# A change to a kernel

A Trainium2 kernel in raw Bass. Each change is traced through the code before it is run; then its result is given, and at the end why.

## The inputs

From the reference program:

~~~python
kernel_name = 'mk_gnn_preln_d4_gnn_r32_2cb539'
~~~

The reference program's inputs, by name, type and shape:

~~~text
x: float32 [3125, 128]
src: int32 [50000]
dst: int32 [50000]
edge_weight: float32 [50000]
L0_gnn_weight: float32 [128, 128]
L0_gnn_bias: float32 [128]
L1_gnn_Wl: float32 [128, 128]
L1_gnn_bl: float32 [128]
L1_gnn_Wr: float32 [128, 128]
L1_gnn_br: float32 [128]
L2_gnn_gat_W0: float32 [8, 128, 16]
L2_gnn_gat_a0_src: float32 [8, 16]
L2_gnn_gat_a0_dst: float32 [8, 16]
L2_gnn_gat_W1: float32 [8, 128, 128]
L2_gnn_gat_a1_src: float32 [8, 128]
L2_gnn_gat_a1_dst: float32 [8, 128]
L2_gnn_gcn_W0: float32 [128, 128]
L2_gnn_gcn_W1: float32 [128, 128]
L3_gnn_t: float32 [10, 128]
L3_gnn_init_weight: float32 [1, 128, 128]
L3_gnn_root_weight: float32 [1, 1, 128, 128]
L3_gnn_bias: float32 [1, 1, 1, 128]
~~~

## The kernel

This version passes the check below. Parts that the changes do not touch are left out, as marked.

~~~python
from contextlib import ExitStack
import concourse.bass as bass
from concourse import mybir
F32, BF16 = mybir.dt.float32, mybir.dt.bfloat16
F32R = mybir.dt.float32r
I32, U32, I16 = mybir.dt.int32, mybir.dt.uint32, mybir.dt.int16
ALU = mybir.AluOpType
ACT = mybir.ActivationFunctionType
AX_X = mybir.AxisListType.X
AX_XY = mybir.AxisListType.XY
P = 128
D = 128
# ... lines 13 to 16 left out
NC = 392
WIN = 16
H = 8
BC = 8
NBATCH = NC // BC
BIG = 1e30
STEPS = 10
GUARD = 5000
# ... lines 25 to 32 left out
        self.sem, self.n = sem, 0
# ... lines 34 to 41 left out
        self.sem, self.base = sem, base
# ... lines 43 to 46 left out
        self.sem, self.end = sem, 0
# ... lines 48 to 50 left out
class Windows:
    def __init__(self, e, table, tag, most=N):
        self.e, self.table, self.tag, self.most, self.regs, self.v = e, table, tag, most, [], []
    def load(self, c0):
        self.free()
        e = self.e
        self.c0 = c0
        self.regs = [e.alloc_register(f"{self.tag}_{c0}_{k}") for k in range(BC)]
        e.reg_load(self.regs, self.table[0:1, c0:c0 + BC])
# ... lines 60 to 64 left out
    def rows(self, table, c):
        return table[bass.ds(self.v[c - self.c0], WIN), :]
    def column(self, ap, c):
        return ap[:, :, bass.ds(self.v[c - self.c0], 1)]
    def of(self, ap, c):
        v = self.v[c - self.c0]
        if len(ap.shape) == 3:
            return ap[:, :, bass.ds(v, WIN)]
        return ap[:, bass.ds(v, WIN)]
# ... lines 74 to 91 left out
def build(nc, a, out):
    ctx = ExitStack()
    with ctx:
        sem = lambda name: ctx.enter_context(nc.semaphore(name))
        arena_at = -(-nc.sbuf_base // 64) * 64
        arena = ctx.enter_context(nc.sbuf_tensor("arena", [P, WORDS], F32))
# ... lines 98 to 135 left out
        iota_w = keep.get([WIN])
# ... lines 137 to 145 left out
        SHARED = keep.get([NC])
# ... lines 147 to 181 left out
        fills_made = sem("fills_made")
        edges_s, edges_d, edges_w = sem("edges_s"), sem("edges_d"), sem("edges_w")
        flat_stored = sem("flat_stored")
# ... lines 185 to 192 left out
        class FirstNorm:
# ... lines 194 to 221 left out
            def rows(self, e):
# ... lines 223 to 225 left out
                for b0, n in groups():
                    for b in range(b0, b0 + n):
                        x = e.activation(self.X[:, b, :], self.X[:, b, :], ACT.Relu, bias=self.shift[:, b:b + 1], scale=self.rs[:, b:b + 1])
                    x.then_inc(self.made.sem, 1)
            def store(self, e):
                for g, (b0, n) in enumerate(groups()):
                    e.wait_ge(self.made.sem, self.made.at(g + 1))
                    e.dma_start(blocks(h_table)[:, b0:b0 + n, :], self.X[:, b0:b0 + n, :]).then_inc(norm_stored, 16)
        def block_end(b):
            return NC if b == NB - 1 else (b + 1) * P // 8 + 6
        def setup():
            scratch = Space(at, keep_end)
            ti = scratch.get([WIN], I32)
            tq = scratch.get([1], I32)
            s0 = Space(at, scratch.word)
            raw = {k: s0.get([T, P], F32 if k == "w" else I32) for k in "sdw"}
            sf, df, rf = s0.get([T, P]), s0.get([T, P]), s0.get([T, P])
            FB = s0.get([NC])
            gtile = s0.get([2], I32)
            bad = s0.get([8])
            cmp = s0.get([T, P])
            ends, ends_i, behind = s0.get([NB - 1]), s0.get([NB - 1], I32), s0.get([NB - 1])
            step = s0.get([NC])
            norm = FirstNorm(s0.word)
            fills = {"s": N, "d": N, "w": 0.0}
            full = E // P
            nf = full - (T - 1) * P
            nr = NC - (T - 1) * P
            turns = [(v, o, t, min(P, NC - t * P)) for v, o in ((sf, SRC), (rf, REL), (raw["w"], WT)) for t in range(T)]
            def pool(e):
                pool_own.do(e.memset(wide, 0.0))
                pool_own.settle(e)
                e.affine_select(out=wide, in_=wide, compare_op=ALU.not_equal, fill=1.0, base=P,
                                pattern=[[-1, 3 * P]], channel_multiplier=1)
                e.memset(ones, 1.0)
                e.memset(onesb, 1.0)
                e.iota(ti, [[1, WIN]], base=0, channel_multiplier=0)
                e.iota(ends_i, [[P, NB - 1]], base=P, channel_multiplier=0)
                e.iota(tq, [[0, 1]], base=0, channel_multiplier=1).then_inc(const_made, 1)
# ... lines 265 to 271 stand in the diff
                e.dma_start(raw[k][0:nf, T - 1, :], v[(T - 1) * P * P:full * P].rearrange("(p e) -> p e", e=P)).then_inc(z, 16)
                e.dma_start(raw[k][nf:nf + 1, T - 1, 0:E - full * P], v[full * P:E].rearrange("(p e) -> p e", p=1)).then_inc(z, 16)
            def act(e):
                e.wait_ge(fills_made, 1)
                load(e, "d", edges_d)
                norm.load(e)
                norm.rows(e)
            def sp(e):
                e.wait_ge(fills_made, 1)
                load(e, "s", edges_s)
# ... lines 282 to 293 stand in the diff
                e.wait_ge(rel_made, 1)
                e.wait_ge(edges_w, 48)
                for j, (v, o, t, n) in enumerate(turns):
                    if j >= 4:
                        e.wait_ge(table_copied, j - 3)
                    e.transpose(banks[:, j % 4, 0:n], v[0:n, t, :], ident[0:n, 0:n]).then_inc(turned_edges, 1)
                for t in range(T):
                    n = min(P, NC - t * P)
                    x = e.matmul(banks[:, 4, t * P:t * P + n], df[0:n, t, 0:1].broadcast_to([n, P]), ident[0:n, 0:n], start=True, stop=True)
                x.then_inc(turned_edges, 1)
                e.wait_ge(bad_counted, 1)
                e.matmul(banks[:, 5, 0:1], ones, bad[:, 7:8], start=True, stop=True).then_inc(flag_summed, 1)
            def dve(e):
                do, settle = dve_own.do, lambda: dve_own.settle(e)
                e.wait_ge(const_made, 1)
                do(e.tensor_copy(identb, ident))
                do(e.tensor_copy(iota_w, ti))
                do(e.tensor_copy(ends, ends_i))
                do(e.tensor_single_scalar(tq, tq, 4, ALU.logical_shift_right))
                do(e.tensor_tensor(add_parts, ident[0:27, 0:9], ident[0:27, 9:18], ALU.add))
                settle()
                do(e.tensor_copy(win_row, tq))
                settle()
                do(e.tensor_scalar(slot_mask, iota_w[:, 0:BC], win_row, None, ALU.is_equal))
                do(e.tensor_tensor(add_parts, add_parts, ident[0:27, 18:27], ALU.add))
                e.wait_ge(edges_s, 48)
                do(e.tensor_copy(sf, raw["s"]))
                e.wait_ge(edges_d, 48)
                do(e.tensor_copy(df, raw["d"]))
                settle()
                for t in range(T - 1):
                    e.tensor_scalar(rf[:, t, :], df[:, t, :], df[:, t, 0:1], None, ALU.subtract)
                e.tensor_scalar(rf[:, T - 1, :], df[:, T - 1, :], df[:, T - 1, 0:1], None, ALU.subtract).then_inc(rel_made, 1)
                norm.variances(e)
                for j, (v, o, t, n) in enumerate(turns):
                    e.wait_ge(turned_edges, j + 1)
                    e.tensor_copy(o[:, t * P:t * P + n], banks[:, j % 4, 0:n]).then_inc(table_copied, 1)
# ... lines 331 to 338 left out
                do(e.tensor_tensor(step[:, 0:NC - 1], FB[:, 1:NC], FB[:, 0:NC - 1], ALU.subtract))
# ... lines 340 to 342 left out
                do(e.tensor_scalar(cmp, rf, float(WIN), None, ALU.is_ge))
# ... lines 344 to 356 left out
                do(e.tensor_scalar(late, step[:, 0:NC - 1], float(WIN), None, ALU.is_gt))
                settle()
                do(e.tensor_reduce(bad[:, 4:5], late, AX_X, ALU.add))
                do(e.tensor_scalar(bad[:, 5:6], FB[:, 0:1], 0.0, None, ALU.not_equal))
                do(e.tensor_tensor(behind, FB[:, block_end(0):block_end(NB - 2) + 1:P // 8], ends, ALU.is_lt))
                do(e.memset(SHARED, 0.0))
# ... lines 363 to 365 left out
                do(e.tensor_tensor(SHARED[:, 0:NC - 1], REL[:, 0:NC - 1], step[:, 0:NC - 1], ALU.is_equal))
# ... lines 367 to 370 left out
        def setup_done(e):
            e.wait_ge(setup_made, 1)
            e.wait_ge(flat_stored, 192)
        def layer_norm_of():
            return ln_var.use(1), ln_std.use(1)
        def layer_norm_dve(e, ln, X, Y, space):
# ... lines 377 to 389 left out
            for b in range(NB):
                do(e.tensor_scalar(Y[:, b, :], X[:, b, :], mv[:, b, 0:1], rs[:, b:b + 1], ALU.subtract, ALU.mult))
# ... lines 392 to 470 left out
        def layer0_edges(early):
            s2 = Space(at, L0_at)
            R, RX, RBANK = L0_RING, 4, 4
            W1 = WIN + 1
# ... lines 475 to 514 left out
            def sp(e):
# ... lines 516 to 539 left out
                for n in NODES:
# ... lines 541 to 561 left out
                    if saved == MOST and not loaded:
# ... lines 563 to 566 left out
                        for k2 in range(2):
                            stored = 16 * len(range(k2, b + 1, 2))
                            e.wait_ge(l1_x_stored[k2], stored)
                            e.wait_ge(l1_h_stored[k2], stored)
# ... lines 571 to 577 left out
            def dve(e):
# ... lines 579 to 589 left out
                do(e.memset(S[:, :, :, WIN], 0.0))
                do(e.memset(STEP[:, NC - 1:NC], 0))
                do(e.tensor_tensor(STEP[:, 0:NC - 1], FI[:, 1:NC], FI[:, 0:NC - 1], ALU.subtract))
# ... lines 593 to 596 left out
                def marks(g):
                    c0 = g * BC
                    if g >= 2:
                        e.wait_ge(l0_summed, c0 - BC)
                    ready["S"] = do(e.tensor_tensor(S[:, g % 2, :, 0:WIN], iota_w.unsqueeze(1).broadcast_to([P, BC, WIN]),
                                                    REL[:, c0:c0 + BC].unsqueeze(2).broadcast_to([P, BC, WIN]), ALU.is_equal))
                def weigh(g):
                    c0 = g * BC
                    e.wait_ge(own, ready["S"])
                    e.tensor_tensor(S[:, g % 2, :, 0:WIN], S[:, g % 2, :, 0:WIN],
                                    WT[:, c0:c0 + BC].unsqueeze(2).broadcast_to([P, BC, WIN]), ALU.mult).then_inc(l0_spread, 1)
# ... lines 608 to 627 left out
                def normal(n):
# ... lines 629 to 632 left out
                    ready[n.b] = do(e.tensor_scalar(Hh[n.k], X_of(n), mv[n.k][:, 0:1], rs[n.k], ALU.subtract, ALU.mult))
# ... lines 634 to 639 left out
                def low(n):
# ... lines 641 to 643 left out
                    e.tensor_tensor(part_of(n.b, 1), Hh[n.k], part_of(n.b, 0), ALU.subtract).then_inc(l1_split, 1)
# ... lines 645 to 783 left out
            def act(e):
                first, steps = Windows(e, FI, "l0"), Windows(e, STEP, "l0s", WIN)
# ... lines 786 to 789 left out
                for c in range(LAST + 1):
                    if 1 <= c <= NC:
# ... lines 792 to 797 left out
                        e.activation(SH[:, j % 4, :].unsqueeze(2), steps.column(windows_in(j), j), ACT.Copy).then_inc(l0_kept, 1)
                    if 3 <= c < NC + 3:
# ... lines 800 to 805 left out
                        e.activation(first.of(C, j), windows_in(j)[:, 1:, 0:WIN], ACT.Copy, scale=SMALL).then_inc(l0_counted, 1)
                        if j:
                            e.wait_ge(l0_acc, j)
                        e.activation(first.of(ACC0, j), windows_in(j)[:, 0, 0:WIN], ACT.Copy).then_inc(l0_acc, 1)
# ... lines 810 to 813 left out
                    if c in take_at:
# ... lines 815 to 820 left out
                        e.activation(CT[i % 2][:, 0:columns], turned_in(i)[:, 0:columns], ACT.Copy, scale=LARGE,
# ... lines 822 to 908 left out
        def layer1_nodes(begin):
# ... lines 910 to 958 left out
            def act(e):
                begin(e)
                for g, (b0, n) in enumerate(groups()):
# ... lines 962 to 965 left out
                    e.activation(Ht[k][:, 0:n * P], banks[:, 6 + k, 0:n * P], ACT.Copy).then_inc(copied.sem, 1)
# ... lines 967 to 1012 left out
        def layer1_tables(begin, early):
# ... lines 1014 to 1052 left out
            def copy_rows(e, g):
# ... lines 1054 to 1057 left out
                e.activation(Ht[g % 2][:, 0:n * P], banks[:, 6, 0:n * P], ACT.Copy).then_inc(copied.sem, 1)
# ... lines 1059 to 1110 left out
            def act(e):
# ... lines 1112 to 1125 left out
                def normed(g):
# ... lines 1127 to 1130 left out
                    for q in range(n):
                        x = e.activation(H2[k][:, q, :], X_of(g)[:, q, :], ACT.Relu, bias=shift[k][:, q:q + 1], scale=rs[k][:, q:q + 1])
                    x.then_inc(made.sem, 1)
                def copy_made(g):
# ... lines 1135 to 1138 left out
                    e.activation(H2t[g % 2][:, 0:n * P], banks[:, 7, 0:n * P], ACT.Copy).then_inc(n1_copied, 1)
                def tables(g):
                    b0, n = GR[g]
                    for b in range(b0, b0 + n):
                        e.wait_ge(n1_table, b + 1)
                        e.activation(T0[:, b, :], banks[:, 4 + b % 2, 0:ROW], ACT.Copy).then_inc(n1_rows, 1)
# ... lines 1145 to 1223 left out
        def scores(i, turn, Hn, V, ES, space, begin):
# ... lines 1225 to 1253 left out
            def act(e):
                for g, (b0, n) in enumerate(groups()):
                    k = g % 2
                    e.wait_ge(turned.sem, turned.at(g + 1))
                    if g >= 2:
                        e.wait_ge(product.sem, product.at(g - 1))
                    e.activation(Ht[k][:, 0:n * P], banks[:, 6 + k, 0:n * P], ACT.Copy).then_inc(copied.sem, 1)
            def dve(e):
                begin(e)
                e.wait_ge(sc_w, 16 * (turn + 1))
                for j in range(2):
                    e.wait_ge(sc_a, 32 * turn + 16 * (j + 1))
                    dve_own.settle(e)
                    e.tensor_tensor(pr, Wg, av, ALU.mult).then_inc(sc_scaled, 1)
                    e.wait_ge(sc_scaled, 2 * turn + j + 1)
                    x = e.tensor_reduce(V[:, j * H:(j + 1) * H], pr, AX_X, ALU.add)
                    if j:
                        x.then_inc(sc_vec, 1)
                    else:
                        dve_own.do(x)
                for g, (b0, n) in enumerate(groups()):
                    k = g % 2
                    e.wait_ge(product.sem, product.at(g + 1))
                    e.tensor_copy(ES[:, b0:b0 + n, :], banks[:, 4 + k, 0:n * 2 * H].rearrange("p (b s) -> p b s", s=2 * H)).then_inc(added.sem, 1)
            return Stage(sp=sp, act=act, dve=dve, pe=pe, done=done)
        def layer2_tables0(begin):
            H2 = at(keep_end, [NB, D])
            space = Space(at, keep_end + NP)
            V, ES = space.get([2 * H]), space.get([NB, 2 * H])
            inner = scores(0, 0, H2, V, ES, space, begin)
            stored = tables_stored.use(48)
            def sp(e):
                inner.sp(e)
                inner.done(e)
                e.dma_start(blocks(gat0_table)[:, :, 0:D], H2).then_inc(stored.sem, 16)
                e.dma_start(blocks(gat0_table)[:, :, D:D + H], ES[:, :, 0:H]).then_inc(stored.sem, 16)
                e.dma_start(blocks(ed_table[0]), ES[:, :, H:2 * H]).then_inc(stored.sem, 16)
            def done(e):
                e.wait_ge(stored.sem, stored.at(48))
# ... lines 1293 to 1299 stand in the diff
        e2_windows = sem("e2_windows")
        of_windows = [sem(f"e2_windows{k}") for k in range(3)]
        e2_hi, e2_rest, e2_mid, e2_split = (sem(f"e2_{k}") for k in ("hi", "rest", "mid", "split"))
        SLOTS, AFTER, LEAD, PER = 10, 11, 2, 3
        def layer2_edges(i, begin, nodes):
            table, row = value_table if i == 0 else gat1_table, 2 * D + H
            acc, GROUPS = (ACC2, 2) if i == 0 else (ACC, H + 1)
            space = Space(at, node_at)
            RB = 5
            RING = RB * BC
            G = at(ring_at, [RING, row])
            R4, R3, RS, RE, RO = 4, 3, 7, 3, 5
            OH = [space.get([BC, WIN + 1], BF16) for _ in range(RO)]
            OHW = [space.get([BC * WIN], BF16) for _ in range(2)]
            OT = [space.get([P]) for _ in range(2)]
            EDR = [space.get([H]) for _ in range(RE)]
            BD = [space.get([BC, H]) for _ in range(2)]
            DLI = [space.get([P + 2], I32, 64) for _ in range(2)]
            DLF = [space.get([P + 2], parts=64) for _ in range(2)]
            EQ = [space.get([P + 1], parts=64) for _ in range(2)]
            MF, MN = ([space.get([P], parts=64) for _ in range(R3)] for _ in range(2))
            Z = [space.get([64]) for _ in range(2)]
            ZT = [space.get([P], parts=64) for _ in range(R3)]
            FW = space.get([P], parts=64)
            ML = [space.get([P], parts=64) for _ in range(R4)]
            MM = space.get([P], parts=64)
            DF = [space.get([P], parts=64) for _ in range(2)]
            A = [space.get([BC, H + 1]) for _ in range(R3)]
            if i:
                S = [space.get([H + 1, WIN + 1]) for _ in range(RS)]
            else:
                OHF, OHV = ([space.get([BC, WIN + 1]) for _ in range(R3)] for _ in range(2))
            AP = [space.get([BC, 3, H + 1], BF16) for _ in range(R3)]
            RST = space.get([BC, H + 1])
            SH = [space.get([GROUPS]) for _ in range(2)]
            SHW = [space.get([1], parts=3 * (H + 1)) for _ in range(2)]
            assert space.word <= end_weights_at
            HS = PER * WIN + 1
# ... lines 1338 to 1342 left out
            sums_in = lambda c: banks[:, bank_of(c), 0:PS].rearrange("p (h w) -> p h w", w=HS)[:, :, c % PER * WIN:c % PER * WIN + WIN + 1]
            weights_in = lambda c: banks[0:3 * (H + 1), bank_of(c), PS + c % PER * WIN:PS + c % PER * WIN + WIN + 1]
            nb0, nc0, ng0, sh0 = i * NBATCH, i * NC, i * NGR, i * (NGR - 1)
            before = lambda ring, k: len(range(k, NBATCH, ring)) if i else 0
            of_rows = gathered[0:RB]
            rows0 = [16 * len(range(k, NC, L0_RING)) + 16 * BC * before(RB, k) for k in range(RB)]
            windows0 = [16 * BC * before(RE, k) for k in range(RE)]
            chunk_at = {SLOTS * (b + 2) + AFTER + j * SLOTS // BC: b * BC + j for b in range(NBATCH) for j in range(BC)}
            sums_at = {s + LEAD: c for s, c in chunk_at.items()}
            def pool(e):
                begin(e)
                e.wait_ge(adj_saved, ADJ)
                for b in range(NBATCH):
                    for c in range(BC * b, BC * b + BC):
                        if c >= RING:
                            e.wait_ge(e2_mm, nc0 + c - RING + 1)
                        gather(e, G[:, c % RING, :], table, SRC[:, c:c + 1]).then_inc(of_rows[b % RB], 16)
            def g_landed(e, b):
                e.wait_ge(of_rows[b % RB], rows0[b % RB] + 16 * BC * (b // RB + 1))
            def sp(e):
                begin(e)
                first = Windows(e, FI, f"e2w_{i}")
                for b in range(NBATCH):
                    if i and b == RE:
                        nodes.begin_sp(e)
                    if i:
                        for g in nodes.sp_at(b):
                            nodes.x_store(e, g)
                            nodes.x_load(e, g + 1)
                    if b >= RE:
                        e.wait_ge(e2_bd, nb0 + b - RE + 1)
                    first.load(b * BC)
                    for j in range(BC):
                        e.dma_start(EDR[b % RE][j * WIN:(j + 1) * WIN, :], first.rows(ed_table[i], b * BC + j)).then_inc(of_windows[b % RE], 16)
                    ap = bass.AP(tensor=dst_flat.tensor, offset=b * BC * P, ap=[[P, BC], [0, H], [1, P + 2]])
                    if b >= 2:
                        e.wait_ge(e2_dstf, nb0 + b - 1)
                    e.dma_start(DLI[b % 2], ap).then_inc(e2_dst[b % 2], 16)
                first.free()
                if i:
                    for b in range(NBATCH, NBATCH + 8):
                        for g in nodes.sp_at(b):
                            nodes.x_store(e, g)
                            nodes.x_load(e, g + 1)
            def dve(e):
                begin(e)
                e.wait_ge(adj_saved, ADJ)
                e.memset(acc[:, :, N + 1:NP], 0.0)
                e.memset(SACC[:, N + 1:NP], 0.0).then_inc(e2_zero, 1)
                def one_hot(b):
# ... lines 1393 to 1405 stand in the diff
                    e.wait_ge(e2_dstf, nb0 + b + 1)
                    if b >= 2:
# ... lines 1408 to 1418 stand in the diff
                        e.wait_ge(e2_edm, nb0 + b - 1)
                    e.tensor_tensor(BD[b % 2], EDR[b % RE].unsqueeze(1).broadcast_to([P, BC, H]),
                                    slot_mask.unsqueeze(2).broadcast_to([P, BC, H]), ALU.mult).then_inc(e2_bd, 1)
                def logits(b):
                    k2, s = b % 2, (b * BC) % RING
                    z = Z[k2].rearrange("p (c h) -> p c h", h=H)
                    e.wait_ge(e2_edm, nb0 + b + 1)
                    g_landed(e, b)
                    if b >= 2:
                        e.wait_ge(e2_zt, nb0 + b - 1)
                    e.tensor_tensor(z, banks[:, 0, P:P + BC * H].rearrange("p (c h) -> p c h", h=H), G[:, s:s + BC, D:D + H], ALU.add).then_inc(e2_sum, 1)
                    e.wait_ge(e2_sum, nb0 + b + 1)
                    e.scalar_tensor_tensor(Z[k2], Z[k2], 0.2, Z[k2], ALU.mult, ALU.max).then_inc(e2_z, 1)
                def scans(b):
                    k4, k3, k2 = b % R4, b % R3, b % 2
                    e.wait_ge(e2_ztc, nb0 + b + 1)
                    e.wait_ge(e2_flags, nb0 + b + 1)
                    if b:
                        e.wait_ge(e2_bw, nb0 + b)
                    e.tensor_tensor_scan(FW, EQ[k2][:, 0:P], ZT[k3], -BIG, ALU.add, ALU.max).then_inc(e2_fw, 1)
                    e.wait_ge(e2_fw, nb0 + b + 1)
                    if b >= R4 - 1:
                        e.wait_ge(e2_ex, nb0 + b - R4 + 2)
                    if b >= R4:
                        e.wait_ge(e2_m2, nb0 + b - R4 + 1)
                    e.tensor_tensor_scan(ML[k4][:, ::-1], EQ[k2][:, P:0:-1], FW[:, ::-1], -BIG, ALU.add, ALU.max).then_inc(e2_bw, 1)
                def maxima(b):
                    k4, k3, k2 = b % R4, b % R3, b % 2
                    o = banks[0:64, 3, 0:2]
                    c0 = b * BC
                    if b >= R3:
                        e.wait_ge(e2_mm, nc0 + c0 + BC - R3 * BC)
                    e.tensor_copy(A[k3][:, :, H], WT[:, c0:c0 + BC])
                    e.wait_ge(e2_ex, nb0 + b + 1)
                    if b:
                        e.wait_ge(e2_less, nb0 + b)
                    e.scalar_tensor_tensor(MM, MF[k3], o[:, 0:1], ML[k4], ALU.add, ALU.max).then_inc(e2_m1, 1)
                    e.wait_ge(e2_m1, nb0 + b + 1)
                    e.scalar_tensor_tensor(MM, MN[k3], o[:, 1:2], MM, ALU.add, ALU.max).then_inc(e2_m2, 1)
                    e.wait_ge(e2_m2, nb0 + b + 1)
                    if b >= 2:
                        e.wait_ge(e2_back, nb0 + b - 1)
                    e.tensor_tensor(DF[k2], ZT[k3], MM, ALU.subtract).then_inc(e2_less, 1)
                def spread(c):
                    b, j = divmod(c, BC)
# ... lines 1464 to 1470 stand in the diff
                        rows = G[:, c % RING, 0:D].rearrange("p (h k) -> p h k", h=H)
                        e.tensor_tensor(rows, rows, A[k3][:, j, 0:H].unsqueeze(2).broadcast_to([P, H, D // H]), ALU.mult).then_inc(e2_spread, 1)
                        return
                    if c >= RS:
                        e.wait_ge(e2_mm, nc0 + c - RS + 1)
                    e.tensor_tensor(S[c % RS], OH[b % RO][:, j, :].unsqueeze(1).broadcast_to([P, H + 1, WIN + 1]),
                                    A[k3][:, j, :].unsqueeze(2).broadcast_to([P, H + 1, WIN + 1]), ALU.mult).then_inc(e2_spread, 1)
                def split(b):
                    k3 = b % R3
                    hi, mid, lo = (AP[k3][:, :, k, :] for k in range(3))
                    e.wait_ge(e2_hi, nb0 + b + 1)
                    if b:
                        e.wait_ge(e2_split, nb0 + b)
                    e.tensor_tensor(RST, A[k3], hi, ALU.subtract).then_inc(e2_rest, 1)
                    e.wait_ge(e2_rest, nb0 + b + 1)
                    e.tensor_copy(mid, RST).then_inc(e2_mid, 1)
                    e.wait_ge(e2_mid, nb0 + b + 1)
                    e.tensor_tensor(lo, RST, mid, ALU.subtract).then_inc(e2_split, 1)
                def share(g):
                    c = PER * g
                    pv, wv = sums_in(c)[:, :, 0], weights_in(c)[:, 0:1]
                    e.wait_ge(e2_kept, ng0 + g + 1)
                    e.tensor_tensor(pv, pv, SH[(g - 1) % 2], ALU.add)
                    e.tensor_tensor(wv, wv, SHW[(g - 1) % 2], ALU.add).then_inc(e2_shared, 1)
                if i:
                    nodes.begin_dve(e)
                for p in range(NBATCH + 4):
                    if i and p == 4:
                        nodes.degrees(e)
                    if i and p == 5:
                        nodes.halves(e)
                    for q in range(SLOTS):
                        c = chunk_at.get(SLOTS * p + q)
                        if c is not None:
                            spread(c)
                            if c % PER == 1 and c > 3 * PER:
                                share(c // PER - 2)
                        if q == 0 and p < NBATCH:
                            one_hot(p)
                        if q == 1 and 1 <= p <= NBATCH:
                            scans(p - 1)
                        if q == 2 and 3 <= p < NBATCH + 3:
                            split(p - 3)
                        if q == 2 and p < NBATCH:
                            expand(p)
                        if q == 5 and 2 <= p < NBATCH + 2:
                            maxima(p - 2)
                        if q == 6 and p < NBATCH:
# ... lines 1519 to 1521 left out
                        if q == 8 and p < NBATCH:
# ... lines 1523 to 1525 left out
            def pe(e):
# ... lines 1527 to 1535 left out
                def turn(b):
                    e.wait_ge(e2_windows, nb0 + b + 1)
# ... lines 1538 to 1541 left out
                def look_up(b):
                    e.wait_ge(e2_ot, nb0 + b + 1)
                    e.wait_ge(e2_bd, nb0 + b + 1)
                    if b:
                        e.wait_ge(e2_sum, nb0 + b)
                    e.matmul(banks[:, 0, P:P + BC * H], OT[b % 2], BD[b % 2].rearrange("p j h -> p (j h)"), start=True, stop=True).then_inc(e2_edm, 1)
# ... lines 1548 to 1552 left out
                def exchange(b):
                    me = ML[b % R4]
                    pr = ML[(b - 1) % R4] if b else None
                    ne = ML[(b + 1) % R4] if b < NBATCH - 1 else None
                    o = banks[0:64, 3, 0:2]
                    e.wait_ge(e2_bw, nb0 + min(b + 2, NBATCH))
# ... lines 1559 to 1572 left out
                def sums(c):
# ... lines 1574 to 1578 left out
                    e.wait_ge(e2_spread, nc0 + c + 1)
                    g_landed(e, b)
                    if begins and g >= NBK:
                        e.wait_ge(e2_sacc, nc0 + PER * (g - NBK + 1))
                    if i == 0:
                        e.wait_ge(e2_hi, b + 1)
                        e.matmul(pv[:, 0, :], rows[:, 0:D], OHF[k3][:, j, :], start=begins, stop=True, skip_group_check=True)
                        e.matmul(pv[:, 1, :], rows[:, D + H:], OHV[k3][:, j, :], start=False, stop=True, skip_group_check=True)
                    else:
                        e.matmul(pv[:, 0:H, :], rows[:, 0:D], S[c % RS][:, 0:H, :], start=begins, stop=True, skip_group_check=True)
                        e.matmul(pv[:, H, :], rows[:, D + H:], S[c % RS][:, H, :], start=False, stop=True, skip_group_check=True)
                    e.wait_ge(e2_split, nb0 + b + 1)
                    e.matmul(weights_in(c), AP[k3][:, j, :, :].rearrange("p k h -> p (k h)"), OH[b % RO][:, j, :],
                             start=False, stop=True, skip_group_check=True).then_inc(e2_mm, 1)
                for p in range(NBATCH + 4):
                    for q in range(SLOTS):
                        c = sums_at.get(SLOTS * p + q)
                        if SLOTS * p + q < 4 * SLOTS + AFTER + LEAD:
                            busy(512, 512, 512)
                        if c is not None:
                            sums(c)
                            busy(512, *(() if i and p >= min(nodes.begins) else (256,)))
                        if i:
                            nodes.pe_at(e, p, q)
                        if q == 1 and p < NBATCH:
                            turn(p)
                        if q == 3 and 2 <= p < NBATCH + 2:
                            exchange(p - 2)
                        if q == 4 and p < NBATCH:
                            look_up(p)
                        if q == 8 and 2 <= p < NBATCH + 2:
                            turn_back(p - 2)
                        if q == 8 and p < NBATCH:
                            turn_logits(p)
            def act(e):
                begin(e)
                e.wait_ge(adj_saved, ADJ)
# ... lines 1616 to 1623 stand in the diff
                def turned(b):
                    e.wait_ge(e2_turned, nb0 + b + 1)
                    if b >= 2:
                        e.wait_ge(e2_edm, nb0 + b - 1)
                    e.activation(OT[b % 2], banks[:, 0, :].bitcast(BF16)[:, 0:P], ACT.Copy).then_inc(e2_ot, 1)
                def logits_turned(b):
                    e.wait_ge(e2_zt, nb0 + b + 1)
                    if b >= R3:
                        e.wait_ge(e2_less, nb0 + b - R3 + 1)
                    e.activation(ZT[b % R3], banks[0:64, 2, 0:P], ACT.Copy).then_inc(e2_ztc, 1)
                def expo(b):
                    e.wait_ge(e2_less, nb0 + b + 1)
                    e.activation(DF[b % 2], DF[b % 2], ACT.Exp).then_inc(e2_exp, 1)
                def turned_back(b):
                    e.wait_ge(e2_back, nb0 + b + 1)
                    if b >= R3:
                        e.wait_ge(e2_mm, nc0 + b * BC + BC - R3 * BC)
                    e.activation(A[b % R3][:, :, 0:H], banks[:, 3, P:P + 64].rearrange("p (c h) -> p c h", h=H), ACT.Copy).then_inc(e2_a, 1)
                def high_part(b):
                    k3 = b % R3
                    e.wait_ge(e2_a, nb0 + b + 1)
                    e.wait_ge(e2_less, nb0 + b + 1)
                    if i == 0:
                        e.activation(OHF[k3], OH[b % RO], ACT.Copy)
                    e.activation(AP[k3][:, :, 0, :], A[k3], ACT.Copy).then_inc(e2_hi, 1)
                def keep_shared(g):
                    c = last_of(g)
                    e.wait_ge(e2_mm, nc0 + c + 1)
                    if g >= 2:
                        e.wait_ge(e2_shared, sh0 + g - 1)
                    e.activation(SH[g % 2], sums_in(c)[:, :, WIN], ACT.Copy)
                    e.activation(SHW[g % 2], weights_in(c)[:, WIN:WIN + 1], ACT.Copy).then_inc(e2_kept, 1)
                def store(c):
                    if c % BC == 0:
                        first.load(c)
                    if c % PER == 0 and c:
                        e.wait_ge(e2_shared, sh0 + c // PER)
                    if c:
                        e.wait_ge(e2_acc, nc0 + c)
                    else:
                        e.wait_ge(e2_zero, i + 1)
                    e.activation(first.of(acc, c), sums_in(c)[:, :, 0:WIN], ACT.Copy).then_inc(e2_acc, 1)
                    if c:
                        e.wait_ge(e2_sacc, nc0 + c)
                    e.activation(first.of(SACC, c), weights_in(c)[:, 0:WIN], ACT.Copy).then_inc(e2_sacc, 1)
                for p in range(NBATCH + 4):
                    for q in range(SLOTS):
                        c = sums_at.get(SLOTS * p + q)
                        if c is not None:
                            if c % PER == 0 and c:
                                keep_shared(c // PER - 1)
                            if c >= 7:
                                store(c - 7)
                        if q == 0 and p < NBATCH:
# ... lines 1678 to 1683 stand in the diff
                            expo(p - 2)
                        if q == 9 and p < NBATCH:
                            logits_turned(p)
                        if q == 9 and 2 <= p < NBATCH + 2:
                            turned_back(p - 2)
                            high_part(p - 2)
                whole = PER * (NGR - 1)
                for c in range(NC - 7, whole):
                    store(c)
                keep_shared(NGR - 1)
                for c in range(whole, NC):
                    store(c)
                first.free()
            return Stage(sp=sp, act=act, pool=pool, dve=dve, pe=pe)
        def l2_edges0_done(e):
            e.wait_ge(e2_sacc, NC)
        def l2_edges1_done(e):
            e.wait_ge(e2_sacc, 2 * NC)
        ws_turned = sem("ws_turned")
        m0_low, m0_exp = sem("m0_low"), sem("m0_exp")
        def weight_sums_pe(e, rows):
            for b in range(NB):
                x = e.matmul(banks[:, 0, b * (H + 1):(b + 1) * (H + 1)], SACC[0:rows, b * P:(b + 1) * P], add_parts[0:rows, :], start=True, stop=True)
            x.then_inc(ws_turned, 1)
        def weight_sums_dve(e, i, SV):
            e.wait_ge(ws_turned, i + 1)
            dve_own.do(e.tensor_scalar_max(SV, banks[:, 0, 0:NB * (H + 1)].rearrange("p (b h) -> p b h", h=H + 1), 1e-16))
            dve_own.settle(e)
            dve_own.do(e.reciprocal(SV, SV))
        def layer2_nodes0(begin, rows, turn=0):
            K = D // H
            space = Space(at, node_at)
            SV = space.get([NB, H + 1])
            Wg, Wc = space.get([H, K]), space.get([D])
            EX = space.get([NB, D])
            V = at(node_at, [2 * H])
            ES = at(node_at + 2 * H, [NB, 2 * H])
# ... lines 1721 to 1786 left out
        def layer2_mid(begin):
# ... lines 1788 to 1856 left out
            def act(e):
                e.wait_ge(sc_scaled, 1)
                def rectified(g):
                    b0, n = spans[g]
                    e.wait_ge(product.sem, product.at(g + 1))
                    for q in range(n):
                        e.activation(X2[:, b0 + q, :], banks[:, 4 + g % 2, q * D:(q + 1) * D], ACT.Relu, scale=SV[:, b0 + q, H:H + 1])
# ... lines 1864 to 1868 left out
                def copy(g):
# ... lines 1870 to 1874 left out
                    e.activation(HT[k][:, 0:n * P], banks[:, 6 + k, 0:n * P], ACT.Copy).then_inc(copied.sem, 1)
# ... lines 1876 to 1881 left out
            def dve(e):
# ... lines 1883 to 1894 left out
                def scale(g):
# ... lines 1896 to 1916 left out
                for g in range(NG + 3):
                    if g < NG:
                        scale(g)
# ... lines 1920 to 1990 left out
        RANGES = [(0, 2 * HALFW), (2 * HALFW, 2 * HALFW), (4 * HALFW, 2 * HALFW), (6 * HALFW, HALFW)]
# ... lines 1992 to 2011 left out
        def weights_t(begin, bank, room, rows=tuple(range(STEPS))):
# ... lines 2013 to 2024 left out
            def dve(e):
# ... lines 2026 to 2030 left out
                e.tensor_scalar(tn, tn, tm[:, 0:1], None, ALU.subtract).then_inc(t_less, 1)
# ... lines 2032 to 2057 left out
        class EndNodes:
# ... lines 2059 to 2130 left out
            def keep_weights(self, e, b):
                weight_sums, three = self.places(b, 0)
                e.wait_ge(self.product.sem, self.product.at(3 * b + 1))
                e.activation(self.SV[b % 2], weight_sums, ACT.Copy).then_inc(self.raw.sem, 1)
            def scaled(self, e, b, part):
# ... lines 2136 to 2138 left out
                for q in range(3):
                    h = 3 * part + q
                    x = e.activation(self.scaled_in(h, 1, b)[:, 0, :], three[:, q, :], ACT.Copy if h < H else ACT.Relu, scale=self.SV[b % 2][:, h:h + 1])
# ... lines 2142 to 2198 left out
            def normed(self, e, g):
                b0, n = self.SPANS[g]
                e.wait_ge(self.rooted.sem, self.rooted.at(g + 1))
                for b in range(b0, b0 + n):
                    x = e.activation(self.home(b), self.XB[:, b - b0, :], ACT.Relu, bias=self.shift[:, b:b + 1], scale=self.rs[:, b:b + 1])
# ... lines 2204 to 2225 left out
            def pe_at(self, e, p, q):
                first, second = self.begins.get(p), self.ends.get(p)
                turned = NBATCH + min(p, NBATCH)
# ... lines 2229 to 2268 left out
        def layer2_end(ends):
# ... lines 2270 to 2289 left out
            def pe(e):
                e.wait_ge(e2_ot, 2 * NBATCH)
                e.wait_ge(e2_sum, 2 * NBATCH)
                e.wait_ge(e2_ztc, 2 * NBATCH)
                e.wait_ge(e2_m2, 2 * NBATCH)
                e.wait_ge(e2_a, 2 * NBATCH)
# ... lines 2296 to 2322 left out
        def diffusion(begin, ends):
# ... lines 2324 to 2436 left out
            def pe(e):
# ... lines 2438 to 2474 left out
                def turn(s, t):
# ... lines 2476 to 2481 left out
                    for q in range(n):
                        b = b0 + q
                        c0 = b * P - RANGES[r][0]
                        rows = P if b < LAST else HALF
                        x = e.transpose(turned_in(bank, q, rows), turned_sum(r)[:, c0:c0 + rows], ident)
                    x.then_inc(d_turned, 1)
                def products(g):
# ... lines 2489 to 2491 left out
                    for q in range(n):
                        b = b0 + q
                        c0 = b * P - RANGES[r][0]
                        rows = P if b < LAST else N - LAST * P
                        x = e.matmul(banks[0:rows, bank, q * D:(q + 1) * D], turned_sum(r)[:, c0:c0 + rows], Wi, start=True, stop=True)
# ... lines 2497 to 2507 left out
            def act(e):
                def high_first(n):
# ... lines 2510 to 2513 left out
                    e.activation(u_part(sb, 0), rows_of(TX[n % 3], sb), ACT.Copy, scale=rows_of(dinvl, sb)[:, sb:sb + 1]).then_inc(d_hi, 1)
                def high(s, t):
                    r, b0, n, bank = TURNS[t]
                    e.wait_ge(d_turned, NT * s + t + 1)
                    for q in range(n):
                        b = b0 + q
                        rows = P if b < LAST else HALF
                        e.activation(u_part(b, 0, rows), turned_in(bank, q, rows), ACT.Copy, scale=rows_of(dinv2l, b, rows)[:, b:b + 1]).then_inc(d_hi, 1)
                def kept(j):
# ... lines 2523 to 2526 left out
                    e.activation(HS[j % 3][:, 0:n * P], banks[:, 7, 0:n * P], ACT.Copy).then_inc(h_copied.sem, 1)
                def scaled_product(g):
# ... lines 2529 to 2532 left out
                    for q in range(n):
                        b = b0 + q
                        rows = P if b < LAST else N - LAST * P
                        x = e.activation(XO[g % 2][0:rows, q, :], banks[0:rows, bank, q * D:(q + 1) * D], ACT.Copy, scale=dinv[0:rows, b:b + 1])
# ... lines 2537 to 2545 left out
                for n in range(-8, COUNT):
                    m = n + AHEAD
                    if 0 <= m < COUNT and paired[m] and PIECE[m][2] == 0:
# ... lines 2549 to 2555 left out
                        e.activation(T_even[:, k:k + 2 * HALFW], both, ACT.Copy).then_inc(d_even_act, 2)
                    elif 0 <= m < COUNT and by_act(m) and not paired[m]:
                        into, counts = even_counts(e, m)
                        e.activation(into, counts, ACT.Copy).then_inc(d_even_act, 1)
# ... lines 2560 to 2573 left out
            def dve(e):
                do, settle = dve_own.do, lambda: dve_own.settle(e)
                def low_first(n):
                    sb = SOURCES[n]
                    e.wait_ge(d_hi, n + 1)
                    e.scalar_tensor_tensor(u_part(sb, 1), rows_of(TX[n % 3], sb), rows_of(dinvl, sb)[:, sb:sb + 1], u_high(sb),
                                           ALU.mult, ALU.subtract).then_inc(d_split, 1)
                def low(s, t):
# ... lines 2582 to 2584 left out
                    for q in range(n):
                        b = b0 + q
                        rows = P if b < LAST else HALF
                        e.scalar_tensor_tensor(u_part(b, 1, rows), turned_in(bank, q, rows), rows_of(dinv2l, b, rows)[:, b:b + 1], u_high(b, rows),
                                               ALU.mult, ALU.subtract).then_inc(d_split, 1)
# ... lines 2590 to 2639 left out
        def output(begin):
# ... lines 2641 to 2676 left out
            def act(e):
                begin(e)
                for g, (b0, n) in enumerate(groups()):
# ... lines 2680 to 2683 left out
                    e.activation(YT[k][:, 0:n * P], banks[:, k, 0:n * P], ACT.Copy).then_inc(copied.sem, 1)
# ... lines 2685 to 2788 left out
        def pass_dve(e, kind, i):
# ... lines 2790 to 2795 left out
            with e.Fori(0, NC):
# ... lines 2797 to 2809 left out
                e.tensor_tensor(KF, KF, DUMP, ALU.subtract).then_inc(turn_dve, 16)
# ... lines 2811 to 2826 left out
                if kind == ATTENTION:
                    logits(EDG).then_inc(turn_pool, 16)
                    my(e, turn_dve)
                    e.tensor_tensor(ZG, EDG, MG, ALU.subtract).then_inc(turn_act, 16)
# ... lines 2831 to 2839 left out
                if kind == MAXIMA:
                    my(e, turn_dve)
                    e.tensor_scalar(EQA, EQA, -1.0, BIG, ALU.add, ALU.mult).then_inc(turn_pe, 16)
# ... lines 2843 to 2911 left out
        def any_attention(i, begin):
# ... lines 2913 to 2934 left out
            def dve(e):
                opened(e, begin)
                clear_dve(e, -BIG, H)
# ... lines 2938 to 3121 left out
~~~

## The check

Each version is built for the chip and then run in the instruction-level simulator with its race detector on. The run must end, and the outputs must be finite and agree with the reference within bounds. A version can fail by a data race, a semaphore race, a deadlock, NaN or inf, wrong values, a read of memory that it has not written, or a refusal by the build. The simulator fills memory that was never written with NaN and refuses most reads of bytes that still belong to an earlier tile.

## Change 1, to the kernel above

~~~diff
--- before.py
+++ after.py
@@ -265,7 +265,8 @@
                 for k in "sdw":
                     e.memset(raw[k][:, T - 1, :], fills[k])
                 e.memset(norm.X[:, NB - 1, :], 0.0)
-                e.memset(gtile, GUARD).then_inc(fills_made, 1)
+                e.memset(gtile[:, 0:1], -GUARD)
+                e.memset(gtile[:, 1:2], GUARD).then_inc(fills_made, 1)
             def load(e, k, z):
                 v = {"s": a["src"], "d": a["dst"], "w": a["edge_weight"]}[k]
                 e.dma_start(raw[k][:, 0:T - 1, :], v[0:(T - 1) * P * P].rearrange("(t p e) -> p t e", p=P, e=P)).then_inc(z, 16)
@@ -282,12 +283,12 @@
                 load(e, "w", edges_w)
                 for k, z, table in (("s", edges_s, src_flat), ("d", edges_d, dst_flat), ("w", edges_w, weight_flat)):
                     flat = table[0:1, :]
-                    guard = gtile[0:1, 0:1] if k != "w" else gtile[0:1, 0:1].bitcast(F32)
+                    guards = gtile if k != "w" else gtile.bitcast(F32)
                     e.wait_ge(z, 48)
                     e.dma_start(flat[:, 1:1 + (T - 1) * P * P].rearrange("o (t p e) -> (o p) t e", p=P, e=P), raw[k][:, 0:T - 1, :]).then_inc(flat_stored, 16)
                     e.dma_start(flat[:, 1 + (T - 1) * P * P:1 + NC * P].rearrange("o (p e) -> (o p) e", e=P), raw[k][0:nr, T - 1, :]).then_inc(flat_stored, 16)
-                    e.dma_start(flat[:, 0:1], guard).then_inc(flat_stored, 16)
-                    e.dma_start(flat[:, NC * P + 1:NC * P + 2], guard).then_inc(flat_stored, 16)
+                    e.dma_start(flat[:, 0:1], guards[0:1, 0:1]).then_inc(flat_stored, 16)
+                    e.dma_start(flat[:, NC * P + 1:NC * P + 2], guards[0:1, 1:2]).then_inc(flat_stored, 16)
                 norm.store(e)
             def pe(e):
                 e.wait_ge(const_made, 1)
@@ -1293,7 +1294,7 @@
             return Stage(sp=sp, act=inner.act, dve=inner.dve, pe=inner.pe, done=done)
         e2_dst = [sem(f"e2_dst{k}") for k in range(2)]
         e2_zero, e2_onehot, e2_dstf, e2_turned, e2_ot = sem("e2_zero"), sem("e2_onehot"), sem("e2_dstf"), sem("e2_turned"), sem("e2_ot")
-        e2_differ, e2_flags, e2_bd, e2_edm = sem("e2_differ"), sem("e2_flags"), sem("e2_bd"), sem("e2_edm")
+        e2_flags, e2_bd, e2_edm = sem("e2_flags"), sem("e2_bd"), sem("e2_edm")
         e2_sum, e2_z, e2_zt, e2_ztc, e2_fw, e2_bw = sem("e2_sum"), sem("e2_z"), sem("e2_zt"), sem("e2_ztc"), sem("e2_fw"), sem("e2_bw")
         e2_ex, e2_m1, e2_m2, e2_less, e2_exp, e2_back, e2_a = (sem(f"e2_{k}") for k in ("ex", "m1", "m2", "less", "exp", "back", "a"))
         e2_spread, e2_mm, e2_kept, e2_shared, e2_acc, e2_sacc = (sem(f"e2_{k}") for k in ("spread", "mm", "kept", "shared", "acc", "sacc"))
@@ -1393,13 +1394,8 @@
                     c0 = b * BC
                     if b >= RO:
                         e.wait_ge(e2_mm, nc0 + c0 + BC - RO * BC)
-                    e.tensor_copy(OH[b % RO][:, :, WIN], SHARED[:, c0:c0 + BC])
                     e.tensor_tensor(OH[b % RO][:, :, 0:WIN], iota_w.unsqueeze(1).broadcast_to([P, BC, WIN]),
                                     REL[:, c0:c0 + BC].unsqueeze(2).broadcast_to([P, BC, WIN]), ALU.is_equal).then_inc(e2_onehot, 1)
-                    e.wait_ge(e2_dst[b % 2], 16 * (before(2, b % 2) + b // 2 + 1))
-                    if b >= 2:
-                        e.wait_ge(e2_flags, nb0 + b - 1)
-                    e.tensor_copy(DLF[b % 2], DLI[b % 2]).then_inc(e2_dstf, 1)
                 def flags(b):
                     k3, k2 = b % R3, b % 2
                     d = DLF[k2]
@@ -1408,11 +1404,9 @@
                         e.wait_ge(e2_bw, nb0 + b - 1)
                     if b >= R3:
                         e.wait_ge(e2_m2, nb0 + b - R3 + 1)
-                    e.tensor_tensor(EQ[k2], d[:, 0:P + 1], d[:, 1:P + 2], ALU.not_equal).then_inc(e2_differ, 1)
                     e.tensor_scalar(MF[k3], d[:, 1:P + 1], d[:, 0:1], -BIG, ALU.not_equal, ALU.mult)
                     e.tensor_scalar(MN[k3], d[:, 1:P + 1], d[:, P + 1:P + 2], -BIG, ALU.not_equal, ALU.mult)
-                    e.wait_ge(e2_differ, nb0 + b + 1)
-                    e.tensor_scalar(EQ[k2], EQ[k2], -BIG, None, ALU.mult).then_inc(e2_flags, 1)
+                    e.tensor_tensor(EQ[k2], d[:, 0:P + 1], d[:, 1:P + 2], ALU.subtract).then_inc(e2_flags, 1)
                 def expand(b):
                     e.wait_ge(of_windows[b % RE], windows0[b % RE] + 16 * BC * (b // RE + 1))
                     if b >= 2:
@@ -1464,7 +1458,7 @@
                     k4, k3 = b % R4, b % R3
                     e.wait_ge(e2_a, nb0 + b + 1)
                     e.wait_ge(e2_less, nb0 + b + 1)
-                    e.wait_ge(e2_onehot, nb0 + b + 1)
+                    e.wait_ge(e2_windows, nb0 + b + 1)
                     if i == 0:
                         if j == 0:
                             e.tensor_tensor(OHV[k3], OH[b % RO], A[k3][:, :, H:H + 1].broadcast_to([P, BC, WIN + 1]), ALU.mult)
@@ -1616,8 +1610,14 @@
                 first = Windows(e, FI, f"e2_{i}")
                 if i:
                     nodes.begin_act(e)
+                def destinations(b):
+                    e.wait_ge(e2_dst[b % 2], 16 * (before(2, b % 2) + b // 2 + 1))
+                    if b >= 2:
+                        e.wait_ge(e2_flags, nb0 + b - 1)
+                    e.activation(DLF[b % 2], DLI[b % 2], ACT.Copy, scale=BIG).then_inc(e2_dstf, 1)
                 def windows_alone(b):
                     e.wait_ge(e2_onehot, nb0 + b + 1)
+                    e.activation(OH[b % RO][:, :, WIN], SHARED[:, b * BC:(b + 1) * BC], ACT.Copy)
                     if b >= 2:
                         e.wait_ge(e2_turned, nb0 + b - 1)
                     e.activation(OHW[b % 2].rearrange("p (c w) -> p c w", w=WIN), OH[b % RO][:, :, 0:WIN], ACT.Copy).then_inc(e2_windows, 1)
@@ -1678,6 +1678,8 @@
                             windows_alone(p)
                         if q == 2 and p < NBATCH:
                             turned(p)
+                        if q == 4 and p < NBATCH:
+                            destinations(p)
                         if i:
                             nodes.act_at(e, p, q)
                         if q == 6 and 2 <= p < NBATCH + 2:
~~~

### Trace

1. The diff, hunk by hunk.
 - Setup, pool: `gtile` gets -GUARD in word 0 and GUARD in word 1; `fills_made` moves to the second memset.
 - Setup, sp: the first guard of the three flat tables comes from word 0 and the last from word 1, with an F32 view for "w".
 - Semaphores: `e2_differ` goes.
 - `one_hot`: loses the SHARED copy and the DLF copy, with its waits on `e2_dst` and `e2_flags`.
 - `flags`: EQ becomes one subtract that carries `e2_flags`; MF and MN come before it.
 - `spread`: waits on `e2_windows` in place of `e2_onehot`.
 - act: new `destinations` (DLI to DLF, times BIG, `e2_dstf`), and `windows_alone` writes OH column WIN.
 - act loop: `destinations(p)` at q == 4.

2. Guards. `s0.get([2], I32)` already holds two words, so `gtile[:, 1:2]` is in bounds. The int32 memsets are followed by one increment, and sp and act wait `fills_made` 1. Pool's cores each run their own share, but completion of the last memset comes after each core's earlier share, so word 0 is covered as the other fills are. Each DMA is still one element, the number of DMAs per table stays 4, and `flat_stored` still reaches 3*4*16 = 192.

3. Float view of the negative guard: -5000 is 0xFFFFEC78, whose exponent field is all ones with a nonzero mantissa, so as F32 it is a NaN. The old 5000 was a tiny subnormal. The NaN lands in `weight_flat` element 0. Does anything consume it? The main path builds WT through `turns` from `raw["w"]`, and the edge layers read WT. The printed lines show no read of `weight_flat`. The copy itself is a DMA that moves bytes without arithmetic. No printed line carries it to an output, but the readers of `weight_flat` are left out, so a small doubt stays.

4. Values of EQ. DLI starts at flat word `b * BC * P` with P + 2 words, so chunk 0 sees d[0] = -5000 and the last chunk, 391, sees d[129] = flat[392*128+1] = 5000. With ascending destinations, d[j] - d[j+1] is 0 for equal neighbours, since both products are the same float, and about -1e30 or lower otherwise. The chunk-0 guard gives about -5e33 and the tail N - 5000 times 1e30, if N is below 5000. Largest magnitude is near 1e34, far below 3.4e38. Both scans add EQ to a state and take the maximum with ZT or FW, so any value at or below -1e30 cuts a segment as before.

5. Could a descending neighbour make EQ positive? A split segment would already spoil the old scans, which need equal destinations side by side. The windows of 16 and the setup test counts presuppose the same order, with other inputs sent elsewhere by the flag. The exact test is left out, so for sorted input the sign holds.

6. MF and MN compare d with d[0] and d[P+1]. Scaling by BIG preserves equality and inequality of integers of this size, so the masks are unchanged. Operands are SBUF F32 on 64 partitions.

7. `destinations` as an instruction: a ScalarE copy with scale, int32 in and F32 out, SBUF to SBUF. The Trainium skill states that ScalarE computes in FP32 internally as func(scale * in + bias); integers under 2^24 convert exactly.

8. DLI and DLF hand-over. b = 0: act waits `e2_dst[0]` 16, writes DLF[0], `e2_dstf` 1; `flags(0)` waits 1. b = 2: sp waits `e2_dstf` 1 before refilling DLI[0]; act waits `e2_dst[0]` 32 and `e2_flags` 1, that is `flags(0)` finished with DLF[0]. b = 48: `e2_dst[0]` 16*25 and `e2_flags` 47. Each `e2_dst` DMA is issued only after act has passed the previous count, so no wait can be met by a mixed pair. For i = 1, `before(2, k)` gives 25 and 24, the earlier totals.

9. Does `e2_flags` on the subtract cover MF and MN? It is last of three VectorE operations, whose queue the Trainium skill (PSUM page) calls strict FIFO. Maxima reads MF and MN only after `e2_ex`, which follows `e2_bw`, which follows `scans` waiting `e2_flags`. EQ's old reader `scans(b-2)` is closed by the `e2_bw` wait at b - 1. The removed multiply was the only in-place read, so the lost `e2_differ` wait leaves no gap.

10. OH column WIN. `windows_alone(b)` waits `e2_onehot` b + 1; that DVE operation came after `e2_mm` had released slot b % 5, and after SHARED was written on the same engine. The write is followed on ScalarE by the OHW copy that raises `e2_windows`. ScalarE is strict FIFO, so the count covers the column write. Readers: `spread` waits `e2_windows`; PE reads OH after `e2_spread`; `high_part` reads it two phases later after waiting ScalarE's own `e2_a`, raised after this write. A reader left on `e2_onehot` alone would race, but only ScalarE itself waits on it in the printed code.

11. Deadlock test. In phase p, `flags(p)` stands at q 6 or later on DVE, since the printed slots before it do not call it. It needs act's q 4. Act's q 4 needs `e2_dst`, `flags(p-2)`, plus act's preceding work: `turned(p)` from PE q 1, and stores whose `e2_mm` comes from spreads at earlier slots. sp's DLI for p needs `destinations(p-2)` and `e2_bd` p - 2. Every edge points to an earlier slot: for p = 5, sp needs `e2_dstf` 4 and `e2_bd` 3, from phases 3 and 2. At p = 48 nothing changes. The last phases call no `destinations`, and all 49 are consumed.

12. `spread(c)` for batch b runs at slot 10(b+2)+11, long after `windows_alone(b)` at 10b, so its new wait cannot form a cycle.

13. Weighing. Orders, counts and values close. The riskiest new access is ScalarE's write of OH column WIN, closed by `spread` waiting `e2_windows`. The residual risk is the NaN bit pattern stored in `weight_flat[0]`, which would matter only if the simulator inspects the copy or an unseen path reads it. A pass is forecast, with NaN as the likeliest alternative.

Verdict before the run: it passes the check (chance of passing: 60 in 100).

### Result

The version produced NaN or inf.

~~~text
NonfiniteError: arena has 1 nan elements, 100%
~~~

## Trying a fix

Step 3 found it: the one `arena` element, 100% NaN, is `gtile` word 0 seen as F32, the source of the first `weight_flat` guard. The simulator refuses that read itself. Only the "w" table needs a finite word there, and word 1 supplies it, as before the change.

~~~diff
--- before.py
+++ after.py
@@ -288,5 +288,5 @@
                     e.dma_start(flat[:, 1:1 + (T - 1) * P * P].rearrange("o (t p e) -> (o p) t e", p=P, e=P), raw[k][:, 0:T - 1, :]).then_inc(flat_stored, 16)
                     e.dma_start(flat[:, 1 + (T - 1) * P * P:1 + NC * P].rearrange("o (p e) -> (o p) e", e=P), raw[k][0:nr, T - 1, :]).then_inc(flat_stored, 16)
-                    e.dma_start(flat[:, 0:1], guards[0:1, 0:1]).then_inc(flat_stored, 16)
+                    e.dma_start(flat[:, 0:1], guards[0:1, 0:1] if k != "w" else guards[0:1, 1:2]).then_inc(flat_stored, 16)
                     e.dma_start(flat[:, NC * P + 1:NC * P + 2], guards[0:1, 1:2]).then_inc(flat_stored, 16)
                 norm.store(e)
~~~

Both "w" guards now come from word 1, whose bits for 5000 are a finite subnormal, as in the passing kernel. The integer tables keep -GUARD in front, so the sign of EQ in chunk 0 stays. `flat_stored` still reaches 192, and no space changes. The remaining risk is a second fault in the edge stages, which the failing run may not have reached: the new ScalarE writes of DLF and OH. Their waits close in the printed code. Chance of passing: 83 in 100.

The patched version passed the check.

The pass confirms the fault: only the source word of the first "w" guard changed. The patch cures it, since no DMA reads word 0 as F32 any more, and gives up nothing the change needs. "word 1 supplies it, as before the change" is inexact: before, both guards came from word 0, and both words held 5000. The ScalarE hunks passed with the rest, not alone; the patched version was not run on a chip.

## Why change 1 failed

The rule that decides the case is that in this simulator even a plain copy stops the run when its operand is typed as a float and holds a NaN. The patched version still copies the same word 0 as I32 for the other two tables, and passes. The rule comes from the message, which names no instruction, and from the passing try; the bit pattern comes from the code. Before the change, one `e.memset(gtile, GUARD)` filled both words with a positive integer, so the float view was finite whichever word was taken.

On a chip the copy would move the four bytes and raise nothing by itself. Whether the NaN in `weight_flat` element 0 would do harm depends on its readers, which are not printed: not run.

The trace in hindsight. Step 3 worked out the NaN and then asked the wrong question: "Does anything consume it?" It took the DMA as exempt because it "moves bytes without arithmetic". The check as printed fails a version by NaN or inf, with no limit to results of arithmetic, and the DMA's source operand was typed F32 by `gtile.bitcast(F32)`. That first read of the word as a float was the place to stop. Step 13 named the right alternative, "if the simulator inspects the copy", but ranked it below a pass.

Step 9 cites strict FIFO for MF and MN. Their reader `maxima` waits on semaphores that follow `e2_flags`, which sits on the last of the three; the patched version keeps this order and passes, so it is no part of the failure. Step 10 leans on FIFO in the same way for the OH column on ScalarE, and the patched version keeps that too.

To carry over. When a guard or fill constant changes in a word that is also read through a float bitcast, work out its bit pattern as that float: a small negative int32 is a NaN, and this simulator refuses it even as the source of a plain DMA.
